# A change to a kernel

A Trainium2 kernel in raw Bass. Each change is traced through the code before it is run; then its result is given, and at the end why.

## The inputs

The reference program's inputs, by name, type and shape:

~~~text
x: float32 [8, 128, 256]
fside_S2_0: float32 [128]
ctx_2048: float32 [8, 128, 256]
L0_attn_Wq: float32 [256, 256]
L0_attn_Wk: float32 [256, 64]
L0_attn_Wv: float32 [256, 64]
L0_attn_Wo: float32 [256, 256]
L0_xattn_k: float32 [16, 256]
L0_ffn_w1: float32 [1024, 256]
L0_ffn_w2: float32 [1024, 256]
L0_ffn_w3: float32 [256, 1024]
~~~

## The kernel

This version passes the check below. Parts that the changes do not touch are left out, as marked.

~~~python
import concourse.bass as bass
import concourse.mybir as mybir
from contextlib import ExitStack
F32 = mybir.dt.float32
BF16 = mybir.dt.bfloat16
F16 = mybir.dt.float16
I8 = mybir.dt.int8
ALU = mybir.AluOpType
ACT = mybir.ActivationFunctionType
AX = mybir.AxisListType
P = 128
B = 8
C = 256
CK = C // P
NH, NKV, HD = 16, 4, 16
GRP = NH // NKV
QKW = (NH + NKV) * HD
QKVW = QKW + NKV * HD
PARTS = 6
AUG = 6
STK = PARTS * HD + AUG
VC = 32
NV = 5
NRING = 4
G, NI = 16, 8
U = 4
FF = 1024
FK = FF // P
QG = 64
QB = 127.0
LN_EPS = 1e-5
Q_EPS = 1e-5
X_LIFT, H_LIFT = 11, 8
T_COS, T_SIN, T_ID, T_MASK, T_AUG, T_SEL = 0, QKW, 2 * QKW, 2 * QKW + P, 2 * QKW + 2 * P, 2 * QKW + 2 * P + (NH + NKV) * AUG
T_END = T_SEL + NH
def at_step(stage, b, *which):
    if 0 <= b < B:
        stage(b, *which)
STATS_GROUPS = (slice(0, 1), slice(1, 2), slice(2, 4), slice(4, B))
def stats_group(b):
    return [n for n, seqs in enumerate(STATS_GROUPS) if seqs.start <= b < seqs.stop][0]
def decoder_layer(nc, x, ctx_t, skip, filt, wqkv, wo, w1t, w2t, w3t, table, out):
    with ExitStack() as stack:
        def sb(name, shape, dt=F32):
            return stack.enter_context(nc.sbuf_tensor(name, shape, dt))
        sems = {}
        def sem(name):
            if name not in sems:
                sems[name] = stack.enter_context(nc.semaphore(name))
            return sems[name]
        tab = sb("tab", [P, T_END])
        ident_bf = sb("ident_bf", [P, P], BF16)
        neg_ident_bf = sb("neg_ident_bf", [P, P], BF16)
        mask_bf = sb("mask_bf", [P, P], BF16)
        sel_bf = sb("sel_bf", [P, NH, P], BF16)
        half_neg = sb("half_neg", [P, B])
        mean_ones = sb("mean_ones", [P, P])
        xs = sb("xs", [P, B, C])
        wqkv_s = sb("wqkv_s", [P, CK, QKVW])
        wo_s = sb("wo_s", [P, CK, C])
        st1 = sb("st1", [P, B, 6])
        mv1 = sb("mv1", [P, B, 2])
        ve1 = sb("ve1", [P, B])
        rs1 = sb("rs1", [P, B])
        xn = sb("xn", [P, 2, C])
        xnT = sb("xnT", [P, 2, CK, P])
        raw = sb("raw", [P, 2, QKVW])
        rot_a = sb("rot_a", [P, QKW])
        rot_b = sb("rot_b", [P, QKW])
        rot = sb("rot", [P, 2, QKW])
        rest = sb("rest", [P, 2, QKW])
        qk = [sb(f"qk{i}", [P, NH + NKV, STK], BF16) for i in range(2)]
        vaug = sb("vaug", [P, NV, NKV, VC])
        qT = sb("qT", [P, 2, NH, P], BF16)
        kT = sb("kT", [P, 2, NKV, P], BF16)
        nmax = sb("nmax", [P, 2, NH])
        nm_parts = sb("nm_parts", [P, 2, P], BF16)
        nmT = sb("nmT", [P, 2, P], BF16)
        pT = sb("pT", [P, 2, NH, P])
        pv = sb("pv", [P, 2, GRP, P])
        rl = sb("rl", [P, 2, NH])
        at = sb("at", [P, 2, C])
# ... lines 83 to 87 left out
        vn = sb("vn", [P, 2, C])
        cT = sb("cT", [P, CK, B, P])
        skip_b = sb("skip_b", [P, P])
        skc = sb("skc", [P, CK, B, P])
        vT = sb("vT", [P, CK, B, P])
        wsk = sb("wsk", [P, CK, B, G])
        toep = sb("toep", [P, U, C])
        kv = sb("kv", [P, 2, CK, B, NI, NI])
        z = sb("z", [P, 2, CK, B, NI, NI])
        oT = sb("oT", [P, CK, B, P])
        w1f = sb("w1f", [P, CK, FF])
        w2f = sb("w2f", [P, CK, FF])
# ... lines 100 to 104 left out
        sw = sb("sw", [P, 3])
        NX, NF = C // QG, FF // QG
        st3 = sb("st3", [P, 2, 6])
        mv3 = sb("mv3", [P, 2, 2])
        ve3 = sb("ve3", [P, 2])
        rs3 = sb("rs3", [P, 2])
        nmean = sb("nmean", [P, 2])
        nb3 = sb("nb3", [P, 2])
        xsc_up = sb("xsc_up", [P, 2, C // QG])
        ln_eps = sb("ln_eps", [P, 1])
        zero = sb("zero", [P, 1])
        x_lift = sb("x_lift", [P, 1])
        h_lift = sb("h_lift", [P, 1])
        x3n = raw[:, :, 0:C]
        xam = sb("xam", [P, 2, NX])
        xrc = sb("xrc", [P, 2, NX])
        xsc = sb("xsc", [P, 2, NX])
        xv = sb("xv", [P, 2, C], I8)
        xq = rest[:, :, 0:C]
        xhi = sb("xhi", [P, 2, CK, P], F16)
        xlo = sb("xlo", [P, 2, CK, P], F16)
        gate = pT[:, 0, :, :].rearrange("p (u h) t -> p u (h t)", u=2)
        hid = pT[:, 1, :, :].rearrange("p (u h) t -> p u (h t)", u=2)
        hq = kv[:, :, :, :, :, :].rearrange("p u k b i j -> p u (k b i j)")
        ham = sb("ham", [P, 2, NF])
        hrc = sb("hrc", [P, 2, NF])
        hsc = sb("hsc", [P, 2, NF])
        hinv_up = sb("hinv_up", [P, 2])
        hinv = sb("hinv", [P, 2])
        htop = sb("htop", [P, 2])
        hrel = sb("hrel", [P, 2, NF])
        hout = sb("hout", [P, B])
        hv = sb("hv", [P, 2, FF])
        hi8 = sb("hi8", [P, 2, FF], I8)
        hhi = sb("hhi", [P, 2, FK, P], F16)
        hlo = sb("hlo", [P, 2, FK, P], F16)
        res = sb("res", [P, 2, C])
        wabs = hhi[:, :, :, :].rearrange("p u k t -> p (u k t)")
        ident = tab[:, T_ID:T_ID + P]
        ring = stack.enter_context(nc.psum_tensor("ring", [P, NRING, 512], F32))
        pq = stack.enter_context(nc.psum_tensor("pq", [P, 2 * 512], BF16))
        pt = stack.enter_context(nc.psum_tensor("pt", [P, 512], F32))
        pproj = stack.enter_context(nc.psum_tensor("pproj", [P, 512], F32))
        pacc = stack.enter_context(nc.psum_tensor("pacc", [P, 512], F32))
        pt_bf = pt[:, :].bitcast(BF16)
        block = stack.enter_context(nc.Block())
        def split(t, n):
            return t.rearrange("p (g e) -> p g e", g=n)
        def repeat(t):
            return t[:, :].rearrange("p (o k) -> p o k", o=1).broadcast_to([P, GRP, P])
        def conv_bank(b):
            return ring[:, b, :] if b < NRING else pt
        def hidden_banks(b):
            return (ring[:, 0, :], ring[:, 1, :]) if b == B - 1 else (pq[:, :].bitcast(F32), pproj[:, :])
        def down_bank(b):
            return pt if b == B - 2 else pacc
        def over(t, n):
            return t.rearrange("p (g o) -> p g o", o=1).broadcast_to([P, t.shape[1], n])
        @block.sync
        def _(sp):
# ... lines 165 to 168 left out
            sp.dma_start(wo_s[:, :, :], wo.rearrange("(k p) n -> p k n", p=P)).then_inc(sem("wo_in"), 16)
            sp.dma_start(skip_b[:, :], skip.rearrange("(o d) -> o d", o=1).broadcast_to([P, P])).then_inc(sem("skip_in"), 16)
            sp.dma_start(cT[:, :, :, :].rearrange("p k b d -> p k (b d)"),
                         ctx_t.rearrange("(k p) n -> p k n", p=P)).then_inc(sem("ctx_in"), 16)
            for name, w, dst in (("w1_in", w1t, w1f), ("w2_in", w2t, w2f), ("w3_in", w3t, w3f)):
# ... lines 174 to 187 left out
        def _(pe):
            mm, tr = nc.tensor.matmul, nc.tensor.transpose
            def t_x(b):
                u = b % 2
                pe.wait_ge(sem("xn_ready"), b + 1)
                if b >= 1:
                    pe.wait_ge(sem("raw_ready"), b)
                if b >= 5:
                    pe.wait_ge(sem("at_ready"), b - 4)
                for k in range(CK):
                    last = tr(pproj[:, k * P:(k + 1) * P], xn[:, u, k * P:(k + 1) * P], ident)
                last.then_inc(sem("xnT_ps"), 1)
            owner = []
            def pt_owner(name, value):
                owner[:] = [(name, value)]
            def pt_free(e):
                for name, value in owner:
                    e.wait_ge(sem(name), value)
            def qkv(b):
                u = b % 2
                pe.wait_ge(sem("xnT_ready"), b + 1)
                if b == 0:
                    pe.wait_ge(sem("wqkv_in"), 16)
                for k in range(CK):
                    last = mm(pproj[:, 0:QKVW], xnT[:, u, k, :], wqkv_s[:, k, :], start=(k == 0), stop=(k == CK - 1))
                last.then_inc(sem("qkv_ps"), 1)
            def t_q(b, r):
                u = b % 2
                if r == 0:
                    pe.wait_ge(sem("k_hi_ready"), 2 * (b + 1))
                    pe.wait_ge(sem("k_mid_ready"), b + 1)
                    pe.wait_ge(sem("low_ready"), 2 * (b + 1))
                if b or r:
                    pe.wait_ge(sem(f"qT_ready{1 - r}"), b + r)
                for i in range(8):
                    last = tr(pq[0:STK, i * P:(i + 1) * P], qk[u][:, 8 * r + i, :], ident_bf[:, :])
                last.then_inc(sem("qT_ps"), 1)
            def t_k(b):
                u = b % 2
                pt_free(pe)
                for g in range(NKV):
                    last = tr(pt_bf[0:STK, g * P:(g + 1) * P], qk[u][:, NH + g, :], ident_bf[:, :])
                last.then_inc(sem("kT_ps"), 1)
                pt_owner("kT_ready", b + 1)
            def scores(b, r):
# ... lines 233 to 237 left out
                if b >= 1:
                    pe.wait_ge(sem("exp_done"), 2 * (b - 1) + r + 1)
                for j in range(2):
                    g = 2 * r + j
                    bank = ring[:, g, :]
                    mm(bank, ident_bf[:, :], repeat(mask_bf), start=True, stop=False)
                    for i in range(GRP):
                        last = mm(bank[:, i * P:(i + 1) * P], qT[0:STK, u, g * GRP + i, :], kT[0:STK, u, g, :],
                                  start=False, stop=(i == GRP - 1))
                last.then_inc(sem("scores_ps"), 1)
            def t_m(b):
                u = b % 2
                pe.wait_ge(sem("nm_ready"), 2 * (b + 1))
                pt_free(pe)
                tr(pt_bf[:, 0:P], nm_parts[:, u, :], ident_bf[:, :]).then_inc(sem("nmT_ps"), 1)
                pt_owner("nmT_ready", b + 1)
            def scores_t(b, r):
                u = b % 2
                if r == 0:
                    pe.wait_ge(sem("nmT_ready"), b + 1)
                pe.wait_ge(sem("max_done"), 2 * b + r + 1)
                for j in range(2):
                    g = 2 * r + j
                    bank = ring[:, g, :]
                    mm(bank, mask_bf[:, :], repeat(ident_bf), start=True, stop=False)
                    mm(bank, kT[0:STK, u, g, :], qT[0:STK, u, g * GRP:(g + 1) * GRP, :], start=False, stop=False)
                    for i in range(GRP):
                        last = mm(bank[:, i * P:(i + 1) * P], sel_bf[:, g * GRP + i, :], nmT[:, u, :],
                                  start=False, stop=(i == GRP - 1))
                last.then_inc(sem("scoresT_ps"), 1)
            def values(b):
                u = b % 2
                pe.wait_ge(sem("vaug_ready"), b + 1)
                if b >= 1:
                    pe.wait_ge(sem("x2_ready"), b)
                pe.wait_ge(sem("exp_done"), 2 * (b + 1))
                for g in range(NKV):
                    last = mm(pacc[g * VC:(g + 1) * VC, :], vaug[:, b % NV, g, :],
                              pT[:, u, g * GRP:(g + 1) * GRP, :].rearrange("p i t -> p (i t)"), start=True, stop=True,
                              tile_position=(0, g * VC))
                last.then_inc(sem("values_ps"), 1)
            def t_p(b):
                pe.wait_ge(sem("pv_ready"), b + 1)
                pe.wait_ge(sem("raw_ready"), min(b + 5, B))
                for i in range(GRP):
                    last = tr(pproj[:, i * P:(i + 1) * P], pv[:, b % 2, i, :], ident)
                last.then_inc(sem("pvT_ps"), 1)
            def t_a(b):
                u = b % 2
                pe.wait_ge(sem("at_ready"), b + 1)
                for k in range(CK):
                    last = tr(pacc[:, k * P:(k + 1) * P], at[:, u, k * P:(k + 1) * P], ident)
                last.then_inc(sem("atT_ps"), 1)
            def project(b):
                u = b % 2
                pe.wait_ge(sem("atT_ready"), b + 1)
                if b == 0:
                    pe.wait_ge(sem("wo_in"), 16)
                for k in range(CK):
                    last = mm(pacc[:, 0:C], atT[:, u, k, :], wo_s[:, k, :], start=(k == 0), stop=(k == CK - 1))
                last.then_inc(sem("proj_ps"), 1)
            def t_v(b):
                u = b % 2
                pe.wait_ge(sem("vn_ready"), b + 1)
                pt_free(pe)
                for k in range(CK):
                    last = tr(pt[:, k * P:(k + 1) * P], vn[:, u, k * P:(k + 1) * P], ident)
                last.then_inc(sem("vT_ps"), 1)
                pt_owner("vT_ready", b + 1)
            pe.wait_ge(sem("table_in"), 16)
            t_x(0)
            qkv(0)
            t_x(1)
            qkv(1)
            t_q(0, 0)
            t_k(0)
            t_q(0, 1)
            t_x(2)
            scores(0, 0)
            scores(0, 1)
            qkv(2)
            t_m(0)
            scores_t(0, 0)
            t_q(1, 0)
            t_k(1)
            scores_t(0, 1)
            t_x(3)
            t_q(1, 1)
            scores(1, 0)
            scores(1, 1)
            qkv(3)
            t_x(4)
            for s in range(1, B + 2):
                if s > 1:
                    at_step(scores, s, 1)
                at_step(project, s - 2)
                if s <= B:
                    at_step(t_v, s - 3)
                at_step(qkv, s + 3)
                at_step(t_m, s)
                at_step(values, s - 1)
                at_step(scores_t, s, 0)
                at_step(t_q, s + 1, 0)
                at_step(t_k, s + 1)
                at_step(t_p, s - 1)
                if s == B:
                    t_v(B - 2)
                at_step(scores_t, s, 1)
                at_step(t_q, s + 1, 1)
                at_step(t_x, s + 4)
                at_step(t_a, s - 1)
                at_step(scores, s + 1, 0)
            t_v(B - 1)
            pe.wait_ge(sem("exp_done"), 2 * B)
            def conv(n, u, later):
                pe.wait_ge(sem(f"toep_in{u}"), n * 16 + 16)
                pe.wait_ge(sem("kv_ready"), n * (CK * U) + CK * (u + 1))
                if later:
                    pe.wait_ge(sem("z_ready"), n * (CK * U) + CK * (u - 1))
                kvu = kv[:, u % 2, :, :, :, :].rearrange("p k b i j -> p k (b i j)")
                mm(ring[:, 2 * (u % 2) + 1, :], toep[:, u, P:C], kvu[:, 0, :], start=True, stop=False)
                mm(ring[:, 2 * (u % 2) + 1, :], toep[:, u, 0:P], kvu[:, 1, :], start=False, stop=True)\
                    .then_inc(sem("conv_done"), 1)
                mm(ring[:, 2 * (u % 2), :], toep[:, u, 0:P], kvu[:, 0, :], start=True, stop=True)\
                    .then_inc(sem("conv_done"), 1)
            for u in range(U):
                conv(0, u, u >= 2)
            pe.wait_ge(sem("asum_ready"), 3)
            pe.wait_ge(sem("ones_ready"), 1)
            pe.wait_ge(sem("x2_ready"), B)
            mm(pacc[:, 0:3], mean_ones[:, :], asum[:, :], start=True, stop=True).then_inc(sem("sw_ps"), 1)
            with pe.Fori(1, G // U) as n:
                for u in range(U):
                    conv(n, u, True)
            owner.clear()
            def t_o(b):
                pe.wait_ge(sem("oT_ready"), G * CK)
                pe.wait_ge(sem("skip_ready"), G * CK)
                if b == 0:
                    pe.wait_ge(sem("z_ready"), G * CK)
                if b >= NRING:
                    pt_free(pe)
                    pt_owner("x3_ready", b + 1)
                n = 0
                for part in (oT, skc):
                    for k in range(CK):
                        last = mm(conv_bank(b)[:, k * P:(k + 1) * P], part[:, k, b, :], ident, is_transpose=True,
                                  start=(n == 0), stop=(n >= CK), skip_group_check=True)
                        n += 1
                last.then_inc(sem("conv_ps"), 1)
            def t_xq(b):
                u = b % 2
                pe.wait_ge(sem("xq_ready"), b + 1)
                if b == 0:
                    pe.wait_ge(sem("vT_ready"), B)
                pt_free(pe)
                for k in range(CK):
                    last = mm(pt[:, k * P:(k + 1) * P], xq[:, u, k * P:(k + 1) * P], ident, is_transpose=True,
                              start=(k == 0), stop=(k == CK - 1))
                last.then_inc(sem("xqT_ps"), 1)
            def less_xhi(b):
                u = b % 2
                pe.wait_ge(sem("xhi_ready"), b + 1)
                mm(pt[:, 0:C], neg_ident_bf[:, :], xhi[:, u, :, :].rearrange("p k t -> p (k t)"), start=False, stop=True,
                   skip_group_check=True)\
                    .then_inc(sem("xlo_ps"), 1)
                pt_owner("xlo_ready", b + 1)
            def up(b, m):
# ... lines 406 to 413 left out
                for f in range(2):
                    n = 0
                    for part in (xhi, xlo):
                        for k in range(CK):
                            last = mm(ring[:, 2 * m + f, :], part[:, u, k, :], w[:, k, f * 512:(f + 1) * 512],
                                      start=(n == 0), stop=(n == 2 * CK - 1))
                            n += 1
                last.then_inc(sem(("gate_ps", "up_ps")[m]), 1)
            def t_h(b):
# ... lines 423 to 431 left out
                for k in range(FK):
                    bank = hidden_banks(b)[k // 4]
                    last = mm(bank[:, (k % 4) * P:(k % 4 + 1) * P], hq[:, u, k * P:(k + 1) * P], ident,
                              is_transpose=True, start=(k % 4 == 0), stop=(k % 4 == 3))
                    if k % 4 == 3:
                        last.then_inc(sem("hT_ps"), 1)
            def less_hhi(b):
                u = b % 2
                for j in range(2):
                    pe.wait_ge(sem("hhi_ready"), 2 * b + j + 1)
                    mm(hidden_banks(b)[j], neg_ident_bf[:, :], hhi[:, u, 4 * j:4 * j + 4, :].rearrange("p k t -> p (k t)"),
                       start=False, stop=True, skip_group_check=True).then_inc(sem("hlo_ps"), 1)
            def down(b):
                u = b % 2
                if b == B - 2:
                    pe.wait_ge(sem("xlo_ready"), B)
                elif b >= 1:
                    pe.wait_ge(sem("out_ready"), min(b, B - 2))
                n = 0
                for j in range(2):
                    pe.wait_ge(sem("hlo_ready"), 2 * b + j + 1)
                    for part in (hhi, hlo):
                        for k in range(4 * j, 4 * j + 4):
                            last = mm(down_bank(b)[:, 0:C], part[:, u, k, :], w3s[:, k, :], start=(n == 0), stop=(n == 2 * FK - 1))
                            n += 1
                last.then_inc(sem("down_ps"), 1)
            pe.wait_ge(sem("sw_ready"), 2)
            pe.wait_ge(sem("neg_ready"), 1)
            for b in range(NRING):
                t_o(b)
            t_xq(0)
            less_xhi(0)
            for s in range(B + 2):
                at_step(up, s, 0)
                at_step(t_h, s - 2)
                at_step(up, s, 1)
                at_step(t_xq, s + 1)
                at_step(less_hhi, s - 2)
                at_step(less_xhi, s + 1)
                at_step(down, s - 2)
                at_step(t_o, s + 4)
        @block.scalar
        def _(act):
            copy = nc.scalar.copy
            act.dma_start(tab[:, :], table).then_inc(sem("table_in"), 16)
            def e_x(b):
                u = b % 2
                act.wait_ge(sem("xnT_ps"), b + 1)
                if b >= 2:
                    act.wait_ge(sem("qkv_ps"), b - 1)
                copy(xnT[:, u, :, :].rearrange("p k t -> p (k t)"), pproj[:, 0:C]).then_inc(sem("xnT_ready"), 1)
            def e_qkv(b):
                u = b % 2
                act.wait_ge(sem("qkv_ps"), b + 1)
                if b >= 2:
                    act.wait_ge(sem("rot_ready"), b - 1)
                    act.wait_ge(sem("vaug_ready"), b - 1)
                copy(raw[:, u, :], pproj[:, 0:QKVW]).then_inc(sem("raw_ready"), 1)
            def hi_parts(b):
                u = b % 2
# ... lines 492 to 499 left out
                dst = qk[u][:, 0:NH, 0:3 * HD].rearrange("p h (s d) -> p h s d", s=3)
                copy(dst, q.rearrange("p h (o d) -> p h o d", o=1).broadcast_to([P, NH, 3, HD])).then_inc(sem("hi_ready"), 1)
                kd = qk[u][:, NH:NH + NKV, :]
                copy(kd[:, :, 0:HD], k).then_inc(sem("hi_ready"), 1)
                copy(kd[:, :, 3 * HD:4 * HD], k).then_inc(sem("k_hi_ready"), 1)
                copy(kd[:, :, 5 * HD:6 * HD], k).then_inc(sem("k_hi_ready"), 1)
            def mids(b):
                u = b % 2
                act.wait_ge(sem("rest_ready"), b + 1)
                q = split(rest[:, u, 0:NH * HD], NH)
                k = split(rest[:, u, NH * HD:QKW], NKV)
                dst = qk[u][:, 0:NH, 3 * HD:5 * HD].rearrange("p h (s d) -> p h s d", s=2)
                copy(dst, q.rearrange("p h (o d) -> p h o d", o=1).broadcast_to([P, NH, 2, HD]))\
                    .then_inc(sem("mid_ready"), 1)
                kd = qk[u][:, NH:NH + NKV, :]
                copy(kd[:, :, HD:2 * HD], k).then_inc(sem("mid_ready"), 1)
                copy(kd[:, :, 4 * HD:5 * HD], k).then_inc(sem("k_mid_ready"), 1)
            def e_k(b):
                u = b % 2
                act.wait_ge(sem("kT_ps"), b + 1)
                if b >= 2:
                    act.wait_ge(sem("scoresT_ps"), 2 * (b - 1))
                copy(kT[0:STK, u, :, :].rearrange("p g t -> p (g t)"), pt_bf[0:STK, 0:NKV * P]).then_inc(sem("kT_ready"), 1)
            def e_m(b):
                u = b % 2
                act.wait_ge(sem("nmT_ps"), b + 1)
                if b >= 2:
                    act.wait_ge(sem("scoresT_ps"), 2 * (b - 1))
                copy(nmT[:, u, :], pt_bf[:, 0:P]).then_inc(sem("nmT_ready"), 1)
            def exps(b, r):
                u = b % 2
                act.wait_ge(sem("scoresT_ps"), 2 * b + r + 1)
                if b >= 2:
                    act.wait_ge(sem("values_ps"), b - 1)
                src = ring[:, 2 * r:2 * r + 2, :].rearrange("p g t -> p (g t)")
                nc.scalar.activation(pT[:, u, 8 * r:8 * r + 8, :].rearrange("p h t -> p (h t)"), src, ACT.Exp)\
                    .then_inc(sem("exp_done"), 1)
            def e_pv(b):
                act.wait_ge(sem("values_ps"), b + 1)
                if b >= 2:
                    act.wait_ge(sem("pvT_ps"), b - 1)
                copy(pv[:, b % 2, :, :].rearrange("p i t -> p (i t)"), pacc[:, :]).then_inc(sem("pv_ready"), 1)
            def e_a(b):
                u = b % 2
                act.wait_ge(sem("atT_ps"), b + 1)
                if b >= 2:
                    act.wait_ge(sem("proj_ps"), b - 1)
                copy(atT[:, u, :, :].rearrange("p k t -> p (k t)"), pacc[:, 0:C]).then_inc(sem("atT_ready"), 1)
            def e_v(b):
                act.wait_ge(sem("vT_ps"), b + 1)
                copy(vT[:, :, b, :], pt[:, 0:C].rearrange("p (k t) -> p k t", k=CK)).then_inc(sem("vT_ready"), 1)
            e_x(0)
            e_qkv(0)
# ... lines 553 to 594 left out
            def e_xq(b):
                u = b % 2
                act.wait_ge(sem("xqT_ps"), b + 1)
                if b >= 2:
                    act.wait_ge(sem("up_ps"), b - 1)
                copy(xhi[:, u, :, :].rearrange("p k t -> p (k t)"), pt[:, 0:C]).then_inc(sem("xhi_ready"), 1)
            def silu(b):
                u = b % 2
                act.wait_ge(sem("gate_ps"), b + 1)
                if b == 0:
                    act.wait_ge(sem("sw_ready"), 2)
                if b >= 2:
                    act.wait_ge(sem("hid_ready"), b - 1)
                nc.scalar.activation(gate[:, u, :], ring[:, 0:2, :].rearrange("p g t -> p (g t)"), ACT.Silu,
                                     scale=sw[:, 0:1]).then_inc(sem("gate_ready"), 1)
            def round_h(b):
                u = b % 2
                act.wait_ge(sem("hscaled"), b + 1)
                if b >= 2:
                    act.wait_ge(sem("hq_ready"), b - 1)
                copy(hi8[:, u, :], hv[:, u, :]).then_inc(sem("hround_ready"), 1)
            def e_h(b, j):
                u = b % 2
                act.wait_ge(sem("hT_ps"), 2 * b + j + 1)
                if b >= 2:
                    act.wait_ge(sem("down_ps"), b - 1)
                src = hidden_banks(b)[j]
                copy(hhi[:, u, 4 * j:4 * j + 4, :].rearrange("p k t -> p (k t)"), src).then_inc(sem("hhi_ready"), 1)
            def low_x(b):
                u = b % 2
                act.wait_ge(sem("xlo_ps"), b + 1)
                copy(xlo[:, u, :, :].rearrange("p k t -> p (k t)"), pt[:, 0:C]).then_inc(sem("xlo_ready"), 1)
            def low_h(b, j):
                u = b % 2
                act.wait_ge(sem("hlo_ps"), 2 * b + j + 1)
                src = hidden_banks(b)[j]
                copy(hlo[:, u, 4 * j:4 * j + 4, :].rearrange("p k t -> p (k t)"), src).then_inc(sem("hlo_ready"), 1)
            def norm3(b):
                u = b % 2
                act.wait_ge(sem("nb3_ready"), b + 1)
                if b >= 2:
                    act.wait_ge(sem("xq_ready"), b - 1)
                nc.scalar.activation(x3n[:, u, :], xs[:, b, :], ACT.Identity, bias=nb3[:, u:u + 1], scale=rs3[:, u:u + 1])\
                    .then_inc(sem("x3n_ready"), 1)
# ... lines 639 to 655 left out
        def _(v):
            V = nc.vector
            tt, ts = V.tensor_tensor, V.tensor_scalar
            def wait(name, value):
                v.wait_ge(sem(name), value)
            def stats1(b):
                wait(f"x_in{min(b, 2)}", 16)
                V.bn_stats(st1[:, b, :], xs[:, b, :]).then_inc(sem("st1_ready"), 1)
                wait("st1_ready", b + 1)
                V.bn_aggr(mv1[:, b, :], st1[:, b, :]).then_inc(sem("mv1_ready"), 1)
                wait("mv1_ready", b + 1)
                ts(ve1[:, b:b + 1], mv1[:, b, 1:2], LN_EPS, None, ALU.add).then_inc(sem("ve1_ready"), 1)
            def stats1_group(n):
                seqs = STATS_GROUPS[n]
                wait("x_in2", 16)
                for b in range(seqs.start, seqs.stop):
                    V.bn_stats(st1[:, b, :], xs[:, b, :]).then_inc(sem("st1_ready"), 1)
                for b in range(seqs.start, seqs.stop):
                    wait("st1_ready", b + 1)
                    V.bn_aggr(mv1[:, b, :], st1[:, b, :]).then_inc(sem("mv1_ready"), 1)
                wait("mv1_ready", seqs.stop)
                ts(ve1[:, seqs], mv1[:, seqs, 1], LN_EPS, None, ALU.add).then_inc(sem("ve1_ready"), 1)
            def norm1(b):
                u = b % 2
                wait("rs1_ready", stats_group(b) + 1)
                if b >= 2:
                    wait("xnT_ps", b - 1)
                ts(xn[:, u, :], xs[:, b, :], mv1[:, b, 0:1], rs1[:, b:b + 1], ALU.subtract, ALU.mult)\
                    .then_inc(sem("xn_ready"), 1)
            def first_cosines():
                wait("raw_ready", 1)
                tt(rot_a[:, :], raw[:, 0, 0:QKW], tab[:, T_COS:T_COS + QKW], ALU.mult).then_inc(sem("first_cos"), 1)
            def rope(b):
                u = b % 2
                if b == 0:
                    wait("first_cos", 1)
                else:
                    wait("cos_terms", b)
                wait("sin_terms", 2 * (b + 1))
                if b >= 2:
                    wait("hi_ready", 2 * (b - 1))
                    wait("k_hi_ready", 2 * (b - 1))
                tt(rot[:, u, :], rot_a[:, :], rot_b[:, :], ALU.add).then_inc(sem("rot_ready"), 1)
            def rests(b):
                u = b % 2
                wait("hi_ready", 2 * (b + 1))
                tt(split(rest[:, u, :], NH + NKV), split(rot[:, u, :], NH + NKV), qk[u][:, :, 0:HD], ALU.subtract)\
                    .then_inc(sem("rest_ready"), 1)
            def lows(b):
                u = b % 2
                wait("mid_ready", 2 * (b + 1))
                r = split(rest[:, u, :], NH + NKV)
                tt(qk[u][:, 0:NH, 5 * HD:6 * HD], r[:, 0:NH, :], qk[u][:, 0:NH, 3 * HD:4 * HD], ALU.subtract)\
                    .then_inc(sem("low_ready"), 1)
                tt(qk[u][:, NH:NH + NKV, 2 * HD:3 * HD], r[:, NH:NH + NKV, :], qk[u][:, NH:NH + NKV, HD:2 * HD],
                   ALU.subtract).then_inc(sem("low_ready"), 1)
            def e_q(b, r):
                u = b % 2
                wait("qT_ps", 2 * b + r + 1)
                if b >= 2:
                    wait("scoresT_ps", 2 * (b - 1))
                V.tensor_copy(qT[0:STK, u, 8 * r:8 * r + 8, :].rearrange("p h t -> p (h t)"), pq[0:STK, :])\
                    .then_inc(sem(f"qT_ready{r}"), 1)
            def maxima(b, r):
# ... lines 720 to 723 left out
                V.tensor_reduce(nmax[:, u, 8 * r:8 * r + 8],
                                ring[:, 2 * r:2 * r + 2, :].rearrange("p g (i k) -> p (g i) k", i=GRP),
                                AX.X, ALU.max, negate=True).then_inc(sem("max_done"), 1)
                if r == 0:
                    return
# ... lines 729 to 736 left out
            def normalise(b):
                u = b % 2
                wait("pvT_ps", b + 1)
                parts = pproj[:, :].rearrange("p (i g c) -> p i g c", i=GRP, g=NKV)
                rlv = rl[:, u, :].rearrange("p (i g) -> p i g", i=GRP)
                V.reciprocal(rlv, parts[:, :, :, HD]).then_inc(sem("rl_ready"), 1)
                wait("rl_ready", b + 1)
                if b >= 2:
                    wait("atT_ps", b - 1)
                tt(at[:, u, :].rearrange("p (g i d) -> p i g d", g=NKV, i=GRP), parts[:, :, :, 0:HD],
                   rl[:, u, :].rearrange("p (i g o) -> p i g o", i=GRP, o=1).broadcast_to([P, GRP, NKV, HD]), ALU.mult)\
                    .then_inc(sem("at_ready"), 1)
            def residual2(b):
                u = b % 2
                wait("proj_ps", b + 1)
                tt(xs[:, b, :], pacc[:, 0:C], xs[:, b, :], ALU.add).then_inc(sem("x2_ready"), 1)
                wait("x2_ready", b + 1)
                V.bn_stats(st2[:, u, :], xs[:, b, :]).then_inc(sem("st2_ready"), 1)
                wait("st2_ready", b + 1)
                V.bn_aggr(mv2[:, u, :], st2[:, u, :]).then_inc(sem("mv2_ready"), 1)
                wait("mv2_ready", b + 1)
                ts(ve2[:, u:u + 1], mv2[:, u, 1:2], LN_EPS, None, ALU.add).then_inc(sem("ve2_ready"), 1)
            def norm2(b):
                u = b % 2
                wait("rs2_ready", b + 1)
                if b >= 2:
                    wait("vT_ps", b - 1)
                ts(vn[:, u, :], xs[:, b, :], mv2[:, u, 0:1], rs2[:, u:u + 1], ALU.subtract, ALU.mult)\
                    .then_inc(sem("vn_ready"), 1)
            stats1(0)
            norm1(0)
            wait("table_in", 16)
            V.tensor_copy(ident_bf[:, :], ident).then_inc(sem("consts_ready"), 1)
            stats1(1)
            aug = split(tab[:, T_AUG:T_AUG + (NH + NKV) * AUG], NH + NKV)
            for u in range(2):
                V.tensor_copy(qk[u][:, :, PARTS * HD:STK], aug).then_inc(sem("aug_ready"), 1)
            norm1(1)
            V.tensor_copy(mask_bf[:, :], tab[:, T_MASK:T_MASK + P]).then_inc(sem("consts_ready"), 1)
            V.tensor_copy(sel_bf[:, :, :], over(tab[:, T_SEL:T_SEL + NH], P)).then_inc(sem("consts_ready"), 1)
            ts(neg_ident_bf[:, :], ident, -1.0, None, ALU.mult).then_inc(sem("neg_ready"), 1)
            first_cosines()
            rope(0)
            stats1_group(2)
            rests(0)
            norm1(2)
            lows(0)
            e_q(0, 0)
            e_q(0, 1)
            rope(1)
            maxima(0, 0)
            rests(1)
            norm1(3)
# ... lines 790 to 801 left out
            for s in range(1, B + 2):
# ... lines 803 to 806 left out
                at_step(norm1, s + 5)
                at_step(rests, s + 2)
                at_step(rope, s + 3)
                if s == B:
                    norm2(B - 2)
                at_step(e_q, s + 1, 0)
                at_step(normalise, s - 1)
                if s != B:
                    at_step(norm2, s - 2)
                at_step(e_q, s + 1, 1)
                at_step(maxima, s + 1, 0)
            def skip_sums(seqs):
                wait("skv_ready", seqs.stop)
                for k in range(CK):
                    V.tensor_reduce(wsk[:, k, seqs, :], skc[:, k, seqs, :].rearrange("p b (g i) -> p b g i", i=NI),
                                    AX.X, ALU.add).then_inc(sem("wsk_ready"), 1)
            skip_sums(slice(0, B - 1))
            skip_sums(slice(B - 1, B))
            def gate_and_sum(n, u):
                chans = bass.ds(n * (U * NI) + u * NI, NI)
                order = (1, 0)
                for i, k in enumerate(order):
                    wait("conv_done", n * (CK * U) + (CK * u + i + 1))
                    y = ring[:, 2 * (u % 2) + k, :].rearrange("p (b i j) -> p b i j", b=B, i=NI)
                    ci = cT[:, k, :, chans].rearrange("p b (i o) -> p b i o", o=1).broadcast_to([P, B, NI, NI])
                    tt(z[:, u % 2, k, :, :, :], y, ci, ALU.mult).then_inc(sem("z_ready"), 1)
                for i, k in enumerate(order):
                    wait("z_ready", n * (CK * U) + (CK * u + i + 1))
                    V.tensor_reduce(oT[:, k, :, chans], z[:, u % 2, k, :, :, :].rearrange("p b i j -> p b j i"),
                                    AX.X, ALU.add).then_inc(sem("oT_ready"), 1)
            for u in range(U):
                gate_and_sum(0, u)
            wait("sw_ps", 1)
            ts(sw[:, 0:2], pacc[:, 0:2], 2.0 ** -X_LIFT, None, ALU.mult).then_inc(sem("sw_ready"), 1)
            ts(sw[:, 2:3], pacc[:, 2:3], 2.0 ** -H_LIFT, None, ALU.mult).then_inc(sem("sw_ready"), 1)
            with v.Fori(1, G // U) as n:
                for u in range(U):
                    gate_and_sum(n, u)
            def residual3(b):
                u = b % 2
                wait("conv_ps", b + 1)
                tt(xs[:, b, :], conv_bank(b)[:, 0:C], xs[:, b, :], ALU.add).then_inc(sem("x3_ready"), 1)
                wait("x3_ready", b + 1)
                V.bn_stats(st3[:, u, :], xs[:, b, :]).then_inc(sem("st3_ready"), 1)
                wait("st3_ready", b + 1)
                if b >= 2:
                    wait("nb3_ready", b - 1)
                V.bn_aggr(mv3[:, u, :], st3[:, u, :]).then_inc(sem("mv3_ready"), 1)
            def scales_x(b):
                u = b % 2
                wait("x3n_ready", b + 1)
                if b >= 2:
                    wait("xq_ready", b - 1)
                scales(xam, xrc, xsc, x3n, NX, "x", b, Q_EPS)
                wait("x_rc", b + 1)
                tt(split(xv[:, u, :], NX), split(x3n[:, u, :], NX), over(xrc[:, u, :], QG), ALU.mult)\
                    .then_inc(sem("xscaled"), 1)
            def scales(am, rc, sc, src, groups, name, b, eps):
                u = b % 2
                V.tensor_reduce(am[:, u, :], split(src[:, u, :], groups), AX.X, ALU.max, apply_absolute_value=True)\
                    .then_inc(sem(name + "_amax"), 1)
                wait(name + "_amax", b + 1)
                ts(sc[:, u, :], am[:, u, :], eps, 1.0 / QB, ALU.max, ALU.mult).then_inc(sem(name + "_sc"), 1)
                wait(name + "_sc", b + 1)
                V.reciprocal(rc[:, u, :], sc[:, u, :]).then_inc(sem(name + "_rc"), 1)
            def hidden(b):
# ... lines 873 to 875 left out
                if b >= 2:
                    wait("hscaled", b - 1)
                V.scalar_tensor_tensor(hid[:, u, :], ring[:, 2:4, :].rearrange("p g t -> p (g t)"), sw[:, 1:2],
                                       gate[:, u, :], ALU.mult, ALU.mult).then_inc(sem("hid_ready"), 1)
                wait("hid_ready", b + 1)
# ... lines 881 to 884 left out
            def dequant_x(b):
                u = b % 2
                wait("xscaled", b + 1)
                wait("xsc_up_ready", b + 1)
                if b >= 2:
                    wait("xqT_ps", b - 1)
                V.scalar_tensor_tensor(split(xq[:, u, :], NX), split(xv[:, u, :], NX), -QB, over(xsc_up[:, u, :], QG),
                                       ALU.max, ALU.mult).then_inc(sem("xq_ready"), 1)
            def scale_last():
                u = (B - 1) % 2
                wait("h_rc", B)
                tt(split(hi8[:, u, :], NF), split(hid[:, u, :], NF), over(hrc[:, u, :], QG), ALU.mult)\
                    .then_inc(sem("last_round"), 1)
            def dequant_h(b):
                u = b % 2
                if b == B - 1:
                    wait("last_round", 1)
                else:
                    wait("hround_ready", b + 1)
                wait("hrel_ready", b + 1)
                if b >= 2:
                    wait("hT_ps", 2 * (b - 1))
                V.scalar_tensor_tensor(split(hq[:, u, :], NF), split(hi8[:, u, :], NF), -QB, over(hrel[:, u, :], QG),
                                       ALU.max, ALU.mult).then_inc(sem("hq_ready"), 1)
            def result(b):
                u = b % 2
                wait("down_ps", b + 1)
                wait("hout_ready", b + 1)
                if b >= 2:
                    wait(f"out_stored{u}", 16 * (b // 2))
                V.scalar_tensor_tensor(res[:, u, :], down_bank(b)[:, 0:C], hout[:, b:b + 1], xs[:, b, :], ALU.mult, ALU.add)\
                    .then_inc(sem("out_ready"), 1)
# ... lines 917 to 940 left out
        def _(gp):
            Q = nc.gpsimd
# ... lines 943 to 953 left out
            def rsqrt1(n):
                gp.wait_ge(sem("ve1_ready"), n + 1)
                which = STATS_GROUPS[n]
                Q.tensor_tensor(rs1[:, which], ve1[:, which], half_neg[:, which], ALU.pow).then_inc(sem("rs1_ready"), 1)
            def v_copy(b):
                gp.wait_ge(sem("raw_ready"), b + 1)
                if b == 0:
                    gp.wait_ge(sem("vaug_ones"), 2)
                if b >= NV:
                    gp.wait_ge(sem("values_ps"), b - NV + 1)
                Q.tensor_copy(vaug[:, b % NV, :, 0:HD], split(raw[:, b % 2, QKW:QKVW], NKV)).then_inc(sem("vaug_ready"), 1)
            def terms(b):
                u = b % 2
                gp.wait_ge(sem("raw_ready"), b + 1)
                if b == 0:
                    gp.wait_ge(sem("table_in"), 16)
                if b >= 1:
                    gp.wait_ge(sem("rot_ready"), b)
                    Q.tensor_tensor(rot_a[:, :], raw[:, u, 0:QKW], tab[:, T_COS:T_COS + QKW], ALU.mult)\
                        .then_inc(sem("cos_terms"), 1)
                rv = raw[:, u, 0:QKW].rearrange("p (h s d) -> p h s d", s=2, d=HD // 2)
                tv = tab[:, T_SIN:T_SIN + QKW].rearrange("p (h s d) -> p h s d", s=2, d=HD // 2)
                ov = rot_b[:, :].rearrange("p (h s d) -> p h s d", s=2, d=HD // 2)
                for s in range(2):
                    Q.tensor_tensor(ov[:, :, s, :], rv[:, :, 1 - s, :], tv[:, :, s, :], ALU.mult)\
                        .then_inc(sem("sin_terms"), 1)
            def skip_sum(b):
                if b == 0:
                    gp.wait_ge(sem("ctx_in"), 16)
                    gp.wait_ge(sem("skip_in"), 16)
                Q.tensor_tensor(skc[:, :, b, :], cT[:, :, b, :],
                                skip_b[:, :].rearrange("p (o d) -> p o d", o=1).broadcast_to([P, CK, P]),
                                ALU.mult).then_inc(sem("skc_ready"), 1)
                gp.wait_ge(sem("vT_ready"), b + 1)
                gp.wait_ge(sem("skc_ready"), b + 1)
                Q.tensor_tensor(skc[:, :, b, :], skc[:, :, b, :], vT[:, :, b, :], ALU.mult).then_inc(sem("skv_ready"), 1)
            def rsqrt2(b):
                u = b % 2
                gp.wait_ge(sem("ve2_ready"), b + 1)
                if b >= 2:
                    gp.wait_ge(sem("vn_ready"), b - 1)
                Q.tensor_tensor(rs2[:, u:u + 1], ve2[:, u:u + 1], half_neg[:, 0:1], ALU.pow).then_inc(sem("rs2_ready"), 1)
            rsqrt1(0)
            rsqrt1(1)
            terms(0)
            v_copy(0)
            rsqrt1(2)
            terms(1)
            v_copy(1)
            terms(2)
            v_copy(2)
            rsqrt1(3)
            terms(3)
            v_copy(3)
            for s in range(1, B + 1):
                at_step(terms, s + 3)
                at_step(v_copy, s + 3)
                at_step(skip_sum, s - 3)
                at_step(rsqrt2, s - 2)
            def products(n, u, k, seqs, name):
                ch = bass.ds(n * (U * NI) + u * NI, NI)
                shape = [P, seqs.stop - seqs.start, NI, NI]
                vi = vT[:, k, seqs, ch].rearrange("p b (i o) -> p b i o", o=1).broadcast_to(shape)
                cj = cT[:, k, seqs, ch].rearrange("p b (o j) -> p b o j", o=1).broadcast_to(shape)
                Q.tensor_tensor(kv[:, u % 2, k, seqs, :, :], vi, cj, ALU.mult).then_inc(sem(name), 1)
            def group_products(n, u):
                gp.wait_ge(sem("conv_done"), n * (CK * U) + CK * (u - 1))
                for k in range(CK):
                    products(n, u, k, slice(0, B), "kv_ready")
            def skip_share(n, u):
                ch = bass.ds(n * (U * NI) + u * NI, NI)
                for k in range(CK):
                    Q.tensor_tensor(skc[:, k, :, ch], cT[:, k, :, ch],
                                    wsk[:, k, :, bass.ds(n * U + u, 1)].broadcast_to([P, B, NI]), ALU.mult)\
                        .then_inc(sem("skip_ready"), 1)
            gp.wait_ge(sem("vT_ready"), B - 1)
            for u in range(2):
                for k in range(CK):
                    products(0, u, k, slice(0, B - 1), "kv_begun")
            skip_sum(B - 2)
            rsqrt2(B - 1)
            gp.wait_ge(sem("vT_ready"), B)
            for u in range(2):
                for k in range(CK):
                    products(0, u, k, slice(B - 1, B), "kv_ready")
            skip_sum(B - 1)
            gp.wait_ge(sem("wsk_ready"), 2 * CK)
# ... lines 1041 to 1049 left out
            def rsqrt3(b):
                u = b % 2
                gp.wait_ge(sem("mv3_ready"), b + 1)
                if b >= 2:
                    gp.wait_ge(sem("x3n_ready"), b - 1)
                Q.tensor_tensor(ve3[:, u:u + 1], mv3[:, u, 1:2], ln_eps[:, :], ALU.add).then_inc(sem("ve3_ready"), 1)
                Q.tensor_tensor(nmean[:, u:u + 1], zero[:, :], mv3[:, u, 0:1], ALU.subtract).then_inc(sem("nmean_ready"), 1)
                gp.wait_ge(sem("ve3_ready"), b + 1)
                Q.tensor_tensor(rs3[:, u:u + 1], ve3[:, u:u + 1], half_neg[:, 0:1], ALU.pow).then_inc(sem("rs3_ready"), 1)
                gp.wait_ge(sem("rs3_ready"), b + 1)
                gp.wait_ge(sem("nmean_ready"), b + 1)
                Q.tensor_tensor(nb3[:, u:u + 1], nmean[:, u:u + 1], rs3[:, u:u + 1], ALU.mult).then_inc(sem("nb3_ready"), 1)
            def scale_h(b):
                u = b % 2
                gp.wait_ge(sem("h_rc"), b + 1)
                if b >= 2:
                    gp.wait_ge(sem("hround_ready"), b - 1)
                Q.tensor_tensor(split(hv[:, u, :], NF), split(hid[:, u, :], NF), over(hrc[:, u, :], QG), ALU.mult)\
                    .then_inc(sem("hscaled"), 1)
            def lift_x(b):
                u = b % 2
                gp.wait_ge(sem("x_sc"), b + 1)
                if b >= 2:
                    gp.wait_ge(sem("xq_ready"), b - 1)
                Q.tensor_tensor(xsc_up[:, u, :], xsc[:, u, :], x_lift[:, :].broadcast_to([P, NX]), ALU.mult)\
                    .then_inc(sem("xsc_up_ready"), 1)
            def relative_h(b):
                u = b % 2
                gp.wait_ge(sem("hinv_ready"), b + 1)
                gp.wait_ge(sem("htop_ready"), b + 1)
                if b >= 2:
                    gp.wait_ge(sem("hq_ready"), b - 1)
                Q.tensor_tensor(hinv_up[:, u:u + 1], hinv[:, u:u + 1], h_lift[:, :], ALU.mult).then_inc(sem("hinv_up_ready"), 1)
                gp.wait_ge(sem("hinv_up_ready"), b + 1)
                Q.tensor_tensor(hrel[:, u, :], hsc[:, u, :], hinv_up[:, u:u + 1].broadcast_to([P, NF]), ALU.mult)\
                    .then_inc(sem("hrel_ready"), 1)
                Q.tensor_tensor(hout[:, b:b + 1], htop[:, u:u + 1], sw[:, 2:3], ALU.mult).then_inc(sem("hout_ready"), 1)
# ... lines 1087 to 1098 left out
def _tables(np):
    half = HD // 2
    theta = (np.float32(1.0) / np.power(np.float32(10000.0), np.arange(half, dtype=np.float32) / np.float32(half))).astype(np.float32)
    freq = np.outer(np.arange(P, dtype=np.float32), theta).astype(np.float32)
    cos, sin = np.cos(freq).astype(np.float32), np.sin(freq).astype(np.float32)
    t = np.zeros((P, T_END), np.float32)
    for h in range(NH + NKV):
        f = np.float32(HD ** -0.5 if h < NH else 1.0)
        c = T_COS + h * HD
        t[:, c:c + half], t[:, c + half:c + HD] = cos * f, cos * f
        c = T_SIN + h * HD
        t[:, c:c + half], t[:, c + half:c + HD] = -sin * f, sin * f
    t[:, T_ID:T_ID + P] = np.eye(P, dtype=np.float32)
    pos = np.arange(P)
    t[:, T_MASK:T_MASK + P] = np.where(pos[None, :] > pos[:, None], np.float32(-2.0 ** 100), np.float32(0.0))
    def parts(a):
        out, rest = [], a.astype(np.float32)
        for _ in range(3):
            bits = rest.view(np.uint32)
            hi = ((bits + np.uint32(0x7FFF) + ((bits >> np.uint32(16)) & np.uint32(1))) & np.uint32(0xFFFF0000)).view(np.float32)
            out.append(hi)
            rest = (rest - hi).astype(np.float32)
        return out
# ... lines 1122 to 1134 left out
def kernel(x, fside_S2_0, ctx_2048, L0_attn_Wq, L0_attn_Wk, L0_attn_Wv, L0_attn_Wo, L0_xattn_k,
# ... lines 1136 to 1151 left out
    }
    nc = bacc.Bacc("TRN2", target_bir_lowering=False, num_devices=1)
    aps = {n: nc.dram_tensor(n, a.shape, F32, kind="ExternalInput").ap() for n, a in arrays.items()}
    out = nc.dram_tensor("out", (B, P, C), F32, kind="ExternalOutput").ap()
# ... lines 1156 to 1159 left out
~~~

## The check

Each version is built for the chip and then run in the instruction-level simulator with its race detector on. The run must end, and the outputs must be finite and agree with the reference within bounds. A version can fail by a data race, a semaphore race, a deadlock, NaN or inf, wrong values, a read of memory that it has not written, or a refusal by the build. The simulator fills memory that was never written with NaN and refuses most reads of bytes that still belong to an earlier tile.

## Change 1, to the kernel above

~~~diff
--- before.py
+++ after.py
@@ -259,8 +259,7 @@
                 for j in range(2):
                     g = 2 * r + j
                     bank = ring[:, g, :]
-                    mm(bank, mask_bf[:, :], repeat(ident_bf), start=True, stop=False)
-                    mm(bank, kT[0:STK, u, g, :], qT[0:STK, u, g * GRP:(g + 1) * GRP, :], start=False, stop=False)
+                    mm(bank, kT[0:STK, u, g, :], qT[0:STK, u, g * GRP:(g + 1) * GRP, :], start=True, stop=False)
                     for i in range(GRP):
                         last = mm(bank[:, i * P:(i + 1) * P], sel_bf[:, g * GRP + i, :], nmT[:, u, :],
                                   start=False, stop=(i == GRP - 1))
@@ -270,7 +269,7 @@
                 pe.wait_ge(sem("vaug_ready"), b + 1)
                 if b >= 1:
                     pe.wait_ge(sem("x2_ready"), b)
-                pe.wait_ge(sem("exp_done"), 2 * (b + 1))
+                pe.wait_ge(sem("p_causal"), 2 * (b + 1))
                 for g in range(NKV):
                     last = mm(pacc[g * VC:(g + 1) * VC, :], vaug[:, b % NV, g, :],
                               pT[:, u, g * GRP:(g + 1) * GRP, :].rearrange("p i t -> p (i t)"), start=True, stop=True,
@@ -977,6 +976,11 @@
                 for s in range(2):
                     Q.tensor_tensor(ov[:, :, s, :], rv[:, :, 1 - s, :], tv[:, :, s, :], ALU.mult)\
                         .then_inc(sem("sin_terms"), 1)
+            def causal(b, r):
+                half = pT[:, b % 2, 8 * r:8 * r + 8, :]
+                gp.wait_ge(sem("exp_done"), 2 * b + r + 1)
+                Q.affine_select(out=half, in_=half, pattern=[[0, 8], [1, P]], compare_op=ALU.is_ge, fill=0.0, base=0,
+                                channel_multiplier=-1).then_inc(sem("p_causal"), 1)
             def skip_sum(b):
                 if b == 0:
                     gp.wait_ge(sem("ctx_in"), 16)
@@ -1005,11 +1009,15 @@
             rsqrt1(3)
             terms(3)
             v_copy(3)
+            causal(0, 0)
+            causal(0, 1)
             for s in range(1, B + 1):
                 at_step(terms, s + 3)
                 at_step(v_copy, s + 3)
                 at_step(skip_sum, s - 3)
                 at_step(rsqrt2, s - 2)
+                at_step(causal, s, 0)
+                at_step(causal, s, 1)
             def products(n, u, k, seqs, name):
                 ch = bass.ds(n * (U * NI) + u * NI, NI)
                 shape = [P, seqs.stop - seqs.start, NI, NI]
~~~

### Trace

1. The diff, hunk by hunk.
- `scores_t`: the opening matmul `mm(bank, mask_bf[:, :], repeat(ident_bf), start=True, stop=False)` goes. The `kT`/`qT` matmul now carries `start=True`. Touches the four `ring` banks; no wait is removed.
- `values`: the wait on `exp_done` becomes `pe.wait_ge(sem("p_causal"), 2 * (b + 1))`.
- New Pool function `causal(b, r)`: waits on `exp_done`, runs `Q.affine_select` in place on `pT[:, b % 2, 8r:8r+8, :]`, increments `p_causal`.
- Pool stream: `causal(0, 0)` and `causal(0, 1)` after `v_copy(3)`; `causal(s, 0)` and `causal(s, 1)` at the end of each loop trip.

2. Does the accumulation group still start properly? The `kT`/`qT` matmul has 102 contraction rows, 128 output partitions and 4 x 128 = 512 fp32 columns, a whole 2 KiB bank. The four `sel_bf` matmuls follow with `start=False` in the same bank. The Trainium skill's PSUM page says the group's first matmul clears the written-bits of its bank and quadrants and overwrites. The first matmul covers all 512 columns, so each later one adds onto fresh data. `pe.wait_ge(sem("max_done"), 2 * b + r + 1)` still stands before the first write.

3. Does the select keep the right triangle? In `scores_t` the partition is the key and the free index is (head, query). The pattern `[[0, 8], [1, P]]` with `channel_multiplier=-1` and `base=0` gives t - p, and `ALU.is_ge` keeps t >= p. At p=0 every query stays; at p=127 only query 127 stays. The table has `pos[None, :] > pos[:, None]`, forbidding key > query. The two agree. The view has 8 x 128 elements, matching the pattern.

4. Is the operand legal on Pool? `pT` is fp32 in SBUF with 128 partitions, and nothing in PSUM is touched. Input and output are the same range, element for element. No new buffer is allocated, so space does not change; one semaphore is added.

5. Ordering of `pT`. The writer is `exps(b, r)`, incrementing `exp_done` to 2b + r + 1. `causal(b, r)` waits for exactly that number and covers the same eight heads. For b=0 the counts are 1 and 2; for b=3, 7 and 8; for b=7, 15 and 16. `values(b)` waits for `p_causal` 2, 8 and 16 respectively. All increments come from one Pool queue, two per sequence. The reuse side: `exps(b)` for b >= 2 waits `values_ps` >= b - 1, so `values(b-2)` has ended, which itself waited for `causal(b-2)`. The overwrite of slot u is therefore ordered after the select as well.

6. Could the Q7 cores read another core's fresh bytes? `causal` touches each partition in place, and `causal(b, 1)` uses different heads from `causal(b, 0)`. Its neighbours `rsqrt2` and `terms` touch other buffers. No cross-partition read arises.

7. Does the Pool queue now block something needed by its own wait? First trip: `causal(0, 1)` needs `scores_t(0, 1)` in the PE prologue, after `t_q(1, 0)`, which needs `terms(1)`, issued earlier on Pool. Before `causal(0, 0)`, `terms(3)` needs `raw_ready` 4 from `qkv(3)`, also in the PE prologue and ahead of `values(0)` at s=1.

8. Middle trip, s=4. Pool runs `terms(7)`, `v_copy(7)`, `skip_sum(1)`, `rsqrt2(2)`, then `causal(4, *)`. `values(4)` stands in PE trip 5. `terms(7)` needs `qkv(7)` of PE trip 4; `v_copy(7)` needs `values_ps` 3, from `values(2)` in trip 3; `skip_sum(1)` needs `t_v(1)` of trip 4; `rsqrt2(2)` needs `project(2)` of trip 4. All precede `values(4)`. In the other direction, `scores_t(4, 1)` sits behind `t_p(3)`, which waits `raw_ready` 8; `e_qkv(7)` needs `rot_ready` 6 and `vaug_ready` 6, done in earlier Pool trips. DVE `rope(7)` in trip 4 needs `terms(7)`, ahead of `causal(4, 0)` on Pool. No cycle in the printed lines. The ACT loop order is left out and is not guessed.

9. Last trip. At s=7 Pool runs `skip_sum(4)`, `rsqrt2(5)`, `causal(7, *)`; `values(7)` in PE trip 8 waits for 16 and gets it. At s=8 `at_step` suppresses `causal(8, *)`. `skip_sum(5)` needs `t_v(5)`, which comes before `values(7)` on PE. Count and order close.

10. What range does `ACT.Exp` now see? Formerly a forbidden key had -2^100 added before the exponential, giving 0. Now it receives s(q, k) minus the row maximum. That maximum comes from `maxima`, a reduction of `ring` after `mm(bank, ident_bf[:, :], repeat(mask_bf), start=True, stop=False)` in `scores`, so it covers only keys k <= q. For q=0 it is s(0, 0) alone. Nothing bounds s(0, 127) - s(0, 0) from above, and fp32 exp overflows past about 88.7.

11. Can the gap get that large? Each q and k head carries `AUG = 6` extra contraction rows: `V.tensor_copy(qk[u][:, :, PARTS * HD:STK], aug)`. These come from the table, per head and per position, and `_tables` has a `parts` helper splitting a value into three bf16 pieces. Six rows are what a bias linear in position needs: three slope pieces against key position, three pieces of slope times query position against one. The lines filling `T_AUG` are left out, so this reading is an inference. With usual slopes for 16 heads, the steepest is 2^-0.5 = 0.707, and at q=0, k=127 the bias alone is 0.707 x 127 = 89.8, beyond 88.7. Content scores shift this by some units over 8 sequences and several keys near 127.

12. Does the select hide the overflow? It replaces k > q by `fill=0.0`, so `values` would see finite numbers if inf survives in `pT` until then. But inf is written by `exps` and read by `affine_select`, which is inf on the way; the check counts that. If no inf arises, the result equals the old one, because allowed entries had 0 added.

13. Weighing. Ordering, semaphore counts, triangle direction and PSUM grouping close on printed lines. The remaining fault is the unmasked exponential with a causal-only shift: likely overflow on the steepest head's first queries. It rests partly on hidden table lines, so a pass remains possible; then the riskiest access would be the in-place select, closed by `gp.wait_ge(sem("exp_done"), 2 * b + r + 1)`. The forecast is inf at the exponential.

Verdict before the run: it produces NaN or inf (chance of passing: 38 in 100).

### Result

The version produced NaN or inf.

~~~text
NonfiniteError: dt.float32@ring_set:[[2048, 128], [1, 1024]]_acted has 3 nonfinite elements, 0.002288818359375%
~~~

## Trying a fix

Steps 10 and 11 found it: the 3 nonfinite elements are among the 131072 (128 x 1024) that `exps` makes from two `ring` banks. The repair must lower the exponent before `ACT.Exp` without PE masking; a constant shift cancels in `normalise`, since numerator and row sum share it.

~~~diff
--- before.py
+++ after.py
@@ -75,4 +75,5 @@
         kT = sb("kT", [P, 2, NKV, P], BF16)
         nmax = sb("nmax", [P, 2, NH])
+        exp_shift = sb("exp_shift", [P, 1])
         nm_parts = sb("nm_parts", [P, 2, P], BF16)
         nmT = sb("nmT", [P, 2, P], BF16)
@@ -532,5 +533,8 @@
                     act.wait_ge(sem("values_ps"), b - 1)
                 src = ring[:, 2 * r:2 * r + 2, :].rearrange("p g t -> p (g t)")
-                nc.scalar.activation(pT[:, u, 8 * r:8 * r + 8, :].rearrange("p h t -> p (h t)"), src, ACT.Exp)\
+                if b == 0:
+                    act.wait_ge(sem("shift_ready"), 1)
+                nc.scalar.activation(pT[:, u, 8 * r:8 * r + 8, :].rearrange("p h t -> p (h t)"), src, ACT.Exp,
+                                     bias=exp_shift[:, 0:1])\
                     .then_inc(sem("exp_done"), 1)
             def e_pv(b):
@@ -763,4 +767,5 @@
                 ts(vn[:, u, :], xs[:, b, :], mv2[:, u, 0:1], rs2[:, u:u + 1], ALU.subtract, ALU.mult)\
                     .then_inc(sem("vn_ready"), 1)
+            V.memset(exp_shift[:, :], -32.0).then_inc(sem("shift_ready"), 1)
             stats1(0)
             norm1(0)
~~~

Overflow now needs a gap above about 120, where the inferred bias gives about 90. The largest allowed term becomes about 1.3e-14, and terms lost to underflow are below about e^-55 of it. The common factor cancels. The constant is written first on Vector and awaited by Scalar. Risks are an unexpectedly large content score, added rounding near 2e-6 before the later int8 steps, and one more buffer and semaphore. These weigh less than the closed fault. Chance of passing: 82 in 100.

The patched version passed the check.

The run confirms that the shifted exponential passes with the select, its waits and the shorter `scores_t` kept; the patched version was not run on a chip. It cures the fault here but leaves a finite margin: gaps above about 120 would still overflow. "must lower the exponent" "without PE masking" is too strong: restoring the mask matmul would also serve, giving up the change's aim.

## Why change 1 failed

The rule is arithmetic from the code plus the check's finiteness test: every entry given to the exponential has to stay in its range, even one that a later select discards. Before the change, the -2^100 that `mask_bf` added in `scores_t` protected the forbidden entries. Whether a chip would be harmed is unclear: a select that truly replaces the inf would leave the output sound (not run).

The trace in hindsight. The forecast was right. Step 10 decided it: the maximum "covers only keys k <= q" while the exponential now sees every key.

Step 8 has one false phrase: "`rot_ready` 6 and `vaug_ready` 6, done in earlier Pool trips". `rot_ready` is incremented by `rope` on the Vector queue; only `vaug_ready` comes from Pool. The order still holds.

Step 11 guessed the bias from left-out `T_AUG` lines. Its 0.707 x 127 = 89.8 recounts. On that guess the bias alone passes 88.7 at distances 127 (one pair) and 126 (two pairs, 89.1): three entries, which fits the message but proves nothing, since content scores shift it. Step 10 also leaned on `maxima`, partly left out. The first run settles the doubt whether the gap is reached. The pass of the patched version agrees that a gap too large for the exponential was the fault, since the patch left the select in place and changed only the exponent's range, with one wait for the constant.

To carry over. When a mask is moved from before an exponential to after it, check that the subtracted maximum also covers the entries no longer masked, or that their excess over it stays within the exponential's range; if neither holds, the forbidden ones can overflow before they are zeroed. A constant shift that cancels in the normalisation widens the margin but does not remove the limit.
